# A change to a kernel

A Trainium2 kernel in Tile for eight cores. Each change is traced through the code before it is run; then its result is given, and at the end why.

## The reference

~~~python
import numpy as np
import jax
import jax.numpy as jnp
def _softmax(x, axis=-1):
    return jax.nn.softmax(x, axis=axis)
def _gelu(x):
    return jax.nn.gelu(x, approximate=True)
def _silu(x):
    return jax.nn.silu(x)
def _sigmoid(x):
    return jax.nn.sigmoid(x)
def _layernorm(x, axis=-1, eps=1e-05):
    m = jnp.mean(x, axis=axis, keepdims=True)
    v = jnp.var(x, axis=axis, keepdims=True)
    return (x - m) / jnp.sqrt(v + eps)
def _scatter_add(tgt, idx, src, axis=0):
    return tgt.at[idx].add(src)
def _segment_sum(src, seg, n):
    return jax.ops.segment_sum(src, seg, n)
kernel_name = 'mk_adj_resnorm_d2_adj_r2_282e44'
def setup_float32(seed: int=0):
    np.random.seed(seed)
    _w = jnp.asarray
    def _rec_inputs():
        import jax
        import jax.numpy as jnp
        _gk = jax.random.key(0)
        x = -0.0002928 + 1 * jax.random.normal(jax.random.fold_in(_gk, 1), (8, 1024, 128), jnp.float32)
        _a = jax.random.bernoulli(jax.random.fold_in(_gk, 2), 0.00390625, (1024, 1024))
        _a = jnp.logical_or(_a, jnp.swapaxes(_a, -1, -2))
        _a = jnp.logical_or(_a, jnp.eye(1024, dtype=bool))
        _af = _a.astype(jnp.float32)
        _af = _af * jax.random.uniform(jax.random.fold_in(_gk, 3), (1024, 1024), jnp.float32, 0.05, 1)
        adj = _af
        return (x, adj)
    x, adj = _rec_inputs()
    def _L0_gnn_setup():
        import jax, jax.numpy as jnp
        import numpy as np
        N = 2048
        NFEAT, NHID, NCLASS = (128, 256, 128)
        B = 4
        def _slconv(x, adj, S, W):
            support = jnp.einsum('bnf,fh->bnh', x, W)
            weighting = adj * S
            return jnp.einsum('nm,bmh->bnh', weighting, support)
        key = jax.random.key(0)
        ks = jax.random.split(key, 6)
        x = jax.random.normal(ks[0], (B, N, NFEAT), dtype=jnp.float32)
        adj = jax.random.uniform(ks[1], (N, N), dtype=jnp.float32)
        S = jnp.ones((N, N), dtype=jnp.float32)
        W1 = jax.random.normal(ks[2], (NFEAT, NHID), dtype=jnp.float32) / np.sqrt(NFEAT)
        W2 = jax.random.normal(ks[3], (NHID, 2 * NHID), dtype=jnp.float32) / np.sqrt(NHID)
        W3 = jax.random.normal(ks[4], (2 * NHID, NCLASS), dtype=jnp.float32) / np.sqrt(2 * NHID)
        return {'x': x, 'adj': adj, 'S': S, 'W1': W1, 'W2': W2, 'W3': W3}
    _L0_gnn_all = _L0_gnn_setup()
    _L0_gnn_in = {k: v for k, v in _L0_gnn_all.items() if k in ('W1', 'W2', 'W3')}
    del _L0_gnn_all
    def _L1_gnn_setup():
        import jax, jax.numpy as jnp
        import numpy as np
        B, T, D, H = (64, 1024, 128, 128)
        MAX_SKIP = 4
        def _lstm_last(Wih, Whh, bih, bhh, xs):
            N, _, Hd = xs.shape
            bias = bih + bhh
            def step(carry, x_t):
                h, c = carry
                g = x_t @ Wih.T + h @ Whh.T + bias
                i, f, gg, o = jnp.split(g, 4, axis=-1)
                c = jax.nn.sigmoid(f) * c + jax.nn.sigmoid(i) * jnp.tanh(gg)
                h = jax.nn.sigmoid(o) * jnp.tanh(c)
                return ((h, c), None)
            init = (jnp.zeros((N, Hd), xs.dtype), jnp.zeros((N, Hd), xs.dtype))
            (h_last, _), _ = jax.lax.scan(step, init, jnp.swapaxes(xs, 0, 1))
            return h_last
        key = jax.random.key(0)
        ks = jax.random.split(key, 8)
        s = 0.05
        x = jax.random.normal(ks[0], (B, T, D), jnp.float32)
        adj = jax.random.uniform(ks[1], (T, T), jnp.float32) / T
        Wg0 = jax.random.normal(ks[2], (D, H), jnp.float32) * s
        bg0 = jnp.zeros((H,), jnp.float32)
        Wg1 = jax.random.normal(ks[3], (H, H), jnp.float32) * s
        bg1 = jnp.zeros((H,), jnp.float32)
        Wih = jax.random.normal(ks[4], (MAX_SKIP, 4 * H, H), jnp.float32) * s
        Whh = jax.random.normal(ks[5], (MAX_SKIP, 4 * H, H), jnp.float32) * s
        bih = jax.random.normal(ks[6], (MAX_SKIP, 4 * H), jnp.float32) * s
        bhh = jax.random.normal(ks[7], (MAX_SKIP, 4 * H), jnp.float32) * s
        return dict(x=x, adj=adj, Wg0=Wg0, bg0=bg0, Wg1=Wg1, bg1=bg1, Wih=Wih, Whh=Whh, bih=bih, bhh=bhh)
    _L1_gnn_all = _L1_gnn_setup()
    _L1_gnn_in = {k: v for k, v in _L1_gnn_all.items() if k in ('Wg0', 'bg0', 'Wg1', 'bg1', 'Wih', 'Whh', 'bih', 'bhh')}
    del _L1_gnn_all
    return {'x': x, 'adj': adj, 'L0_gnn_W1': _L0_gnn_in['W1'], 'L0_gnn_W2': _L0_gnn_in['W2'], 'L0_gnn_W3': _L0_gnn_in['W3'], 'L1_gnn_Wg0': _L1_gnn_in['Wg0'], 'L1_gnn_bg0': _L1_gnn_in['bg0'], 'L1_gnn_Wg1': _L1_gnn_in['Wg1'], 'L1_gnn_bg1': _L1_gnn_in['bg1'], 'L1_gnn_Wih': _L1_gnn_in['Wih'], 'L1_gnn_Whh': _L1_gnn_in['Whh'], 'L1_gnn_bih': _L1_gnn_in['bih'], 'L1_gnn_bhh': _L1_gnn_in['bhh']}
def reference_float32(x, adj, L0_gnn_W1, L0_gnn_W2, L0_gnn_W3, L1_gnn_Wg0, L1_gnn_bg0, L1_gnn_Wg1, L1_gnn_bg1, L1_gnn_Wih, L1_gnn_Whh, L1_gnn_bih, L1_gnn_bhh):
    import jax
    import jax.numpy as jnp
    def _L0_gnn_ref(x, adj, S, W1, W2, W3):
        import jax, jax.numpy as jnp
        import numpy as np
        N = 2048
        NFEAT, NHID, NCLASS = (128, 256, 128)
        B = 4
        def _slconv(x, adj, S, W):
            support = jnp.einsum('bnf,fh->bnh', x, W)
            weighting = adj * S
            return jnp.einsum('nm,bmh->bnh', weighting, support)
        h = jax.nn.relu(_slconv(x, adj, S, W1))
        h = jax.nn.relu(_slconv(h, adj, S, W2))
        return _slconv(h, adj, S, W3)
    def _L1_gnn_ref(x, adj, Wg0, bg0, Wg1, bg1, Wih, Whh, bih, bhh):
        import jax, jax.numpy as jnp
        import numpy as np
        B, T, D, H = (64, 1024, 128, 128)
        MAX_SKIP = 4
        def _lstm_last(Wih, Whh, bih, bhh, xs):
            N, _, Hd = xs.shape
            bias = bih + bhh
            def step(carry, x_t):
                h, c = carry
                g = x_t @ Wih.T + h @ Whh.T + bias
                i, f, gg, o = jnp.split(g, 4, axis=-1)
                c = jax.nn.sigmoid(f) * c + jax.nn.sigmoid(i) * jnp.tanh(gg)
                h = jax.nn.sigmoid(o) * jnp.tanh(c)
                return ((h, c), None)
            init = (jnp.zeros((N, Hd), xs.dtype), jnp.zeros((N, Hd), xs.dtype))
            (h_last, _), _ = jax.lax.scan(step, init, jnp.swapaxes(xs, 0, 1))
            return h_last
        h = jax.nn.relu(jnp.einsum('ts,bsh->bth', adj, x @ Wg0 + bg0))
        h = jax.nn.relu(jnp.einsum('ts,bsh->bth', adj, h @ Wg1 + bg1))
        Bv, Tv, Hd = h.shape
        for p in range(1, MAX_SKIP + 1):
            nw = Tv // p
            wins = h[:, :nw * p, :].reshape(Bv * nw, p, Hd)
            last = _lstm_last(Wih[p - 1], Whh[p - 1], bih[p - 1], bhh[p - 1], wins)
            idx = jnp.arange(nw) * p + (p - 1)
            h = h.at[:, idx, :].set(last.reshape(Bv, nw, Hd))
        return h
    x = _layernorm(x + _L0_gnn_ref(x, adj, adj, L0_gnn_W1, L0_gnn_W2, L0_gnn_W3), axis=-1)
    x = _layernorm(x + _L1_gnn_ref(x, adj, L1_gnn_Wg0, L1_gnn_bg0, L1_gnn_Wg1, L1_gnn_bg1, L1_gnn_Wih, L1_gnn_Whh, L1_gnn_bih, L1_gnn_bhh), axis=-1)
    return x
_drawn_inputs = setup_float32
def setup_float32(seed=0):
    import zlib
    import numpy as np
    out = dict(_drawn_inputs(seed))
    spreads = {'L1_gnn_bg0': (0.0, 0.1), 'L1_gnn_bg1': (0.0, 0.487)}
    factors = {'L1_gnn_Whh': 8.0, 'L1_gnn_bih': 3.003, 'L1_gnn_bhh': 3.059}
    for name, (base, spread) in spreads.items():
        noise = np.random.default_rng([zlib.crc32(name.encode()), seed]).standard_normal(out[name].shape)
        drawn = base * np.exp(spread * noise) if base else spread * noise
        out[name] = jnp.asarray(drawn.astype(out[name].dtype))
    for name, factor in factors.items():
        out[name] = (out[name] * factor).astype(out[name].dtype)
    return out
def setup_inputs():
    return {k: jnp.asarray(v).astype(jnp.bfloat16) for k, v in setup_float32(0).items()}
def reference(**inputs):
    out = reference_float32(**{k: v.astype(jnp.float32) for k, v in inputs.items()})
    return jax.tree.map(lambda v: v.astype(jnp.bfloat16), out)
~~~

## The kernel

This version passes the check below.

~~~python
from contextlib import ExitStack
import concourse.bass as bass
import concourse.tile as tile
from concourse import mybir
from concourse.replica_groups import get_cc_xor_peer_info
ENG = mybir.EngineType
BF = mybir.dt.bfloat16
F32 = mybir.dt.float32
ACT = mybir.ActivationFunctionType
ALU = mybir.AluOpType
PSUM = bass.MemoryType.PSUM
P = 128
EPS = 1e-5
STREAMS = ((0, 384), (384, 768), (768, 1024))
GATES = (1, 0, 3, 2)
def input_shard_spec():
    return {"x": (("core_a", "core_b", "hbm"), None, None)}
def kernel(tc, ins, outs):
    nc = tc.nc
    out = outs[0]
    x, adj = ins["x"], ins["adj"]
    with (
        tc.tile_pool(name="const", bufs=1) as const,
        tc.tile_pool(name="work", bufs=2) as work,
        tc.tile_pool(name="cell", bufs=4) as cell,
    ):
        ones = const.tile([P, 512], BF, name="ones")
        nc.vector.memset(ones[:], 1.0)
        xs = const.tile([P, 8, P], BF, name="xs")
        for hf in range(2):
            nc.scalar.dma_start(
                out=xs[:, hf * 4:hf * 4 + 4, :], in_=x[0, hf * 512:hf * 512 + 512].rearrange("(t p) f -> p t f", p=P)
            )
        w1 = const.tile([P, 256], BF, name="w1")
        nc.scalar.dma_start(out=w1[:], in_=ins["L0_gnn_W1"][:, :])
        at = const.tile([P, 8, 1024], BF, name="at")
        wt = const.tile([P, 8, 1024], BF, name="wt")
        for nt in range(8):
            nc.sync.dma_start_transpose(
                out=at[:, :, nt * P:(nt + 1) * P], in_=adj[nt * P:(nt + 1) * P, :]
            )
        w2 = const.tile([P, 2, 512], BF, name="w2")
        nc.sync.dma_start(out=w2[:], in_=ins["L0_gnn_W2"].rearrange("(k p) h -> p k h", p=P))
        w3 = const.tile([P, 4, P], BF, name="w3")
        nc.sync.dma_start(out=w3[:], in_=ins["L0_gnn_W3"].rearrange("(k p) h -> p k h", p=P))
        wg = []
        for l in range(2):
            t = const.tile([P, P], BF, name=f"wg{l}")
            nc.sync.dma_start(out=t[:], in_=ins[f"L1_gnn_Wg{l}"][:, :])
            wg.append(t)
        bg0 = const.tile([P, P], BF, name="bg0")
        nc.sync.dma_start(out=bg0[:], in_=ins["L1_gnn_bg0"].rearrange("(o h) -> o h", o=1).to_broadcast([P, P]))
        bg1 = const.tile([P, P], BF, name="bg1")
        nc.gpsimd.memset(bg1[:], 0.0)
        nc.sync.dma_start(out=bg1[0:1, :], in_=ins["L1_gnn_bg1"].rearrange("(o h) -> o h", o=1))
        bg1_all = const.tile([P, P], BF, name="bg1_all")
        nc.sync.dma_start(out=bg1_all[:], in_=ins["L1_gnn_bg1"].rearrange("(o h) -> o h", o=1).to_broadcast([P, P]))
        wihT = const.tile([P, 1, 2048], BF, name="wihT")
        whhT = const.tile([P, 1, 1536], BF, name="whhT")
        nc.sync.dma_start_transpose(out=wihT[:], in_=ins["L1_gnn_Wih"].rearrange("s g h -> (s g) h"))
        nc.sync.dma_start_transpose(out=whhT[:], in_=ins["L1_gnn_Whh"][1:4].rearrange("s g h -> (s g) h"))
        bias = const.tile([P, 2048], BF, name="bias")
        nc.gpsimd.memset(bias[:], 0.0)
        nc.sync.dma_start(out=bias[0:1, :], in_=ins["L1_gnn_bih"].rearrange("(o s) g -> o (s g)", o=1))
        nc.sync.dma_start(out=bias[1:2, :], in_=ins["L1_gnn_bhh"].rearrange("(o s) g -> o (s g)", o=1))
        mhalf = const.tile([P, 8], F32, name="mhalf")
        nc.vector.memset(mhalf[:], -0.5)
        frac = const.tile([P, 1], BF, name="frac")
        nc.vector.memset(frac[:], 1.0 / P)
        ident = const.tile([P, P], BF, name="ident")
        nc.gpsimd.memset(ident[:], 1.0)
        nc.gpsimd.affine_select(
            out=ident[:], in_=ident[:], pattern=[[-1, P]], base=0, channel_multiplier=1,
            compare_op=ALU.is_equal, fill=0.0,
        )
        warm = work.tile([P, 1], BF, name="warm")
        nc.scalar.activation(warm[:], ones[:, 0:1], ACT.Sigmoid)
        mine = [const.tile([P, 2, P], BF, name=f"mine{i}") for i in range(5)]
        every = [const.tile([P, 8, 2, P], BF, name=f"every{i}") for i in range(5)]
        def centered(t, k, name):
            s = work.tile([P, k], F32, name="s" + name)
            for i in range(0, k, 2):
                nc.vector.tensor_reduce(
                    out=s[:, i:i + 2], in_=t[:, i:i + 2, :], axis=mybir.AxisListType.X, op=ALU.add, negate=True
                )
            nc.vector.tensor_scalar_mul(out=s[:], in0=s[:], scalar1=1.0 / P)
            c = const.tile([P, k, P], BF, name="c" + name)
            nc.gpsimd.tensor_tensor(
                out=c[:], in0=t[:], in1=s[:].rearrange("p (k o) -> p k o", o=1).to_broadcast([P, k, P]), op=ALU.add
            )
            return c
        yb = const.tile([P, 1024], BF, name="yb")
        sq = const.tile([P, 1024], BF, name="sq")
        u0 = const.tile([P, 8, P], BF, name="u0")
        rstd = const.tile([P, 8], F32, name="rstd")
        toss = const.tile([P, 2], F32, name="toss")
        h0T = const.tile([P, 1024], BF, name="h0T")
        u1 = const.tile([P, 8, P], BF, name="u1")
        x1T = const.tile([P, 1024], BF, name="x1T")
        epst = const.tile([P, 1], F32, name="epst")
        nc.vector.memset(epst[:], EPS)
        cmat = const.tile([P, P], BF, name="cmat")
        nc.gpsimd.tensor_scalar(out=cmat[:], in0=ident[:], scalar1=1.0 / P, scalar2=None, op0=ALU.subtract)
        H = const.tile([P, 1024], BF, name="H")
        last = const.tile([P, 256], BF, name="last")
        psum = ExitStack()
        banks = psum.enter_context(tc.tile_pool(name="banks", bufs=8, space=PSUM))
        if True:
            free = [banks.tile([P, 512], F32, name="bank") for _ in range(8)]
            a2p = [[free.pop(0) for nh in range(2)] for c in range(2)]
            def mm():
                free.append(free.pop(0))
                return free[-1]
            def take():
                return free.pop(0)
            ps = mm()
            for i in range(8):
                nc.tensor.matmul(ps[:], lhsT=ones[:, :P], rhs=ones[:], start=True, stop=True)
            h1 = const.tile([P, 8, 256], BF, name="h1")
            def layer2(i):
                for nh in range(i // 4 + 1):
                    hi = min(i + 1, nh * 4 + 4)
                    for c in range(2):
                        nc.tensor.matmul(
                            a2p[c][nh][:, :hi * P - nh * 512], lhsT=h1[:, i, c * P:(c + 1) * P],
                            rhs=wt[:, i, nh * 512:hi * P], start=i == nh * 4, stop=i == 7, skip_group_check=True,
                        )
                    if nh == i // 4:
                        for mt in range(i):
                            for c in range(2):
                                nc.tensor.matmul(
                                    a2p[c][nh][:, i * P - nh * 512:(i + 1) * P - nh * 512],
                                    lhsT=h1[:, mt, c * P:(c + 1) * P], rhs=wt[:, mt, i * P:(i + 1) * P],
                                    start=False, stop=False, skip_group_check=True,
                                )
            manual = ExitStack()
            manual.enter_context(tc.manual_schedule(engines={ENG.PE, ENG.Activation, ENG.DVE, ENG.Pool, ENG.SP}))
            a1s = [None] * 8
            def layer1(nt):
                ns = slice(nt * P, (nt + 1) * P)
                nc.vector.tensor_tensor(out=wt[:, :, ns], in0=at[:, :, ns], in1=at[:, :, ns], op=ALU.mult)
                ps = mm()
                for mt in range(8):
                    nc.tensor.matmul(ps[:, :P], lhsT=xs[:, mt, :], rhs=wt[:, mt, ns], start=mt == 0, stop=mt == 7)
                a1s[nt] = work.tile([P, P], BF, name="a1")
                nc.scalar.activation(a1s[nt][:], ps[:, :P], ACT.Copy)
            def expand1(nt):
                ps = mm()
                nc.tensor.matmul(ps[:, :256], lhsT=a1s[nt][:], rhs=w1[:], start=True, stop=True)
                nc.scalar.activation(h1[:, nt, :], ps[:, :256], ACT.Relu)
            for nt in range(8):
                layer1(nt)
                if nt:
                    expand1(nt - 1)
                if nt > 1:
                    layer2(nt - 2)
            expand1(7)
            layer2(6)
            layer2(7)
            xc = centered(xs, 8, "x")
            w3c = centered(w3, 4, "w")
            s3 = const.tile([P, 8, P], BF, name="s3")
            a2 = const.tile([P, 2, 1024], BF, name="a2")
            h2 = const.tile([P, 4, 1024], BF, name="h2")
            def evac_relu(eng, out, ps):
                if eng:
                    nc.vector.tensor_scalar_max(out=out, in0=ps, scalar1=0.0)
                else:
                    nc.scalar.activation(out, ps, ACT.Relu)
            def evac(eng, out, ps):
                if eng:
                    nc.vector.tensor_copy(out=out, in_=ps)
                else:
                    nc.scalar.activation(out, ps, ACT.Copy)
            def hidden(nh, hcs):
                ns = slice(nh * 512, nh * 512 + 512)
                for hc in hcs:
                    ps = mm()
                    for k in range(2):
                        nc.tensor.matmul(ps[:], lhsT=w2[:, k, hc * P:(hc + 1) * P], rhs=a2[:, k, ns], start=k == 0, stop=k == 1)
                    evac_relu(hc % 2, h2[:, hc, ns], ps[:])
            def support(nh):
                ps = mm()
                for q in range(4):
                    nt = nh * 4 + q
                    for k in range(4):
                        nc.tensor.matmul(
                            ps[:, q * P:(q + 1) * P], lhsT=h2[:, k, nt * P:(nt + 1) * P], rhs=w3c[:, k, :],
                            start=k == 0, stop=k == 3,
                        )
                evac(1 - nh, s3[:, nh * 4:nh * 4 + 4, :], ps[:].rearrange("p (a b) -> p a b", a=4))
            def aggregate(pt, lhs, w, lo, hi, mts, start=False):
                for mt in mts:
                    nc.tensor.matmul(
                        pt, lhsT=lhs[:, mt, :], rhs=w[:, mt, lo:hi], start=start and mt == 0, stop=mt == 7,
                        skip_group_check=True,
                    )
            for nh in range(2):
                for c in range(2):
                    evac(c, a2[:, c, nh * 512:nh * 512 + 512], a2p[c][nh][:])
            free += [t for pair in a2p for t in pair]
            hidden(0, range(4))
            hidden(1, range(4))
            support(0)
            support(1)
            nc.scalar.activation(toss[:, 0:1], s3[:, 4, 0:1], ACT.Sqrt, bias=epst[:], scale=0.0)
        yp = [None] * 4
        def third(nh, m0):
            for g in range(2):
                q = nh * 2 + g
                if m0 == 0:
                    yp[q] = mm()[:, :256]
                    for i in range(2):
                        nc.tensor.matmul(
                            yp[q][:, i * P:i * P + P], lhsT=xc[:, q * 2 + i, :], rhs=ident[:], start=i == 0, stop=False,
                            skip_group_check=True,
                        )
                aggregate(yp[q], s3, wt, q * 256, q * 256 + 256, range(m0, m0 + 4))
        def squares(q):
            nc.scalar.activation(sq[:, q * 256:q * 256 + 256], yp[q], ACT.Square)
        def plain(eng, q):
            evac(eng, yb[:, q * 256:q * 256 + 256], yp[q])
        def scale(nh):
            ts = slice(nh * 4, nh * 4 + 4)
            vp = mm()
            for q in range(4):
                lo = nh * 512 + q * P
                nc.tensor.matmul(vp[:, q:q + 1], lhsT=sq[:, lo:lo + P], rhs=frac[:], start=True, stop=True)
            nc.scalar.activation(rstd[:, ts], vp[:, :4], ACT.Sqrt, bias=epst[:])
            nc.vector.reciprocal(out=rstd[:, ts], in_=rstd[:, ts])
        def first_weights(nh):
            ps = mm()
            for q in range(4):
                lo = nh * 512 + q * P
                nc.tensor.matmul(ps[:, q * P:(q + 1) * P], lhsT=yb[:, lo:lo + P], rhs=wg[0][:], start=True, stop=True)
            for q in range(4):
                nt = nh * 4 + q
                nc.vector.scalar_tensor_tensor(
                    out=u0[:, nt, :], in0=ps[:, q * P:(q + 1) * P], scalar=rstd[:, nt:nt + 1], in1=bg0[:],
                    op0=ALU.mult, op1=ALU.add,
                )
        row = nc.dram_tensor("rstd_row", [1024], F32)
        rstd_all = const.tile([P, 1024], F32, name="rstd_all")
        def residual():
            nc.sync.dma_start(out=row[:].rearrange("(t p) -> p t", p=P), in_=rstd[:])
            nc.sync.dma_start(out=rstd_all[:], in_=row[:].rearrange("(o n) -> o n", o=1).to_broadcast([P, 1024]))
            nc.gpsimd.tensor_tensor(out=x1T[:], in0=yb[:], in1=rstd_all[:], op=ALU.mult)
        third(0, 0)
        third(0, 4)
        squares(0)
        plain(1, 1)
        squares(1)
        plain(1, 0)
        third(1, 0)
        scale(0)
        first_weights(0)
        third(1, 4)
        squares(2)
        squares(3)
        plain(0, 2)
        plain(1, 3)
        hp = [None] * 4
        def first(nh, m0, m1):
            for mt in range(m0, m1):
                for g in range(2):
                    q = nh * 2 + g
                    if mt == 0:
                        hp[q] = mm()[:, :256]
                    aggregate(hp[q], u0, at, q * 256, q * 256 + 256, (mt,), start=True)
        up = [None] * 4
        def second_bias(q):
            up[q] = mm()
            for i in range(2):
                nc.tensor.matmul(
                    up[q][:, i * P:i * P + P], lhsT=ones[:, :P], rhs=bg1[:], start=i == 0, stop=False,
                    skip_group_check=True,
                )
        def rectify(nh):
            for g in range(2):
                q = nh * 2 + g
                evac_relu(g, h0T[:, q * 256:q * 256 + 256], hp[q])
        def second_weights(nh):
            for g in range(2):
                q = nh * 2 + g
                plus = up[q] is None
                if plus:
                    up[q] = mm()
                for i in range(2):
                    nt = q * 2 + i
                    nc.tensor.matmul(
                        up[q][:, i * P:i * P + P], lhsT=h0T[:, nt * P:(nt + 1) * P], rhs=wg[1][:],
                        start=plus and i == 0, stop=True, skip_group_check=True,
                    )
                out, ps = u1[:, q * 2:q * 2 + 2, :], up[q][:, :256].rearrange("p (a b) -> p a b", a=2)
                if plus:
                    nc.vector.tensor_tensor(
                        out=out, in0=ps, in1=bg1_all[:].rearrange("p (o h) -> p o h", o=1).to_broadcast([P, 2, P]), op=ALU.add
                    )
                else:
                    evac(0, out, ps)
        first(0, 0, 4)
        scale(1)
        first_weights(1)
        residual()
        nc.scalar.activation(toss[:, 1:2], rstd[:, 4:5], ACT.Sigmoid)
        first(1, 0, 4)
        first(0, 4, 8)
        rectify(0)
        second_bias(1)
        first(1, 4, 7)
        second_weights(0)
        first(1, 7, 8)
        rectify(1)
        sp = [None] * 3
        def second(i, m0):
            lo, hi = STREAMS[i]
            if m0 == 0:
                sp[i] = take() if i == 2 else mm()
            aggregate(sp[i][:, :hi - lo], u1, at, lo, hi, range(m0, m0 + 4), start=m0 == 0)
        def settle(i, eng):
            lo, hi = STREAMS[i]
            evac_relu(eng, H[:, lo:hi], sp[i][:, :hi - lo])
        second(0, 0)
        second_weights(1)
        second(1, 0)
        slots = [(1, 0, q * 256, 256, {}) for q in range(4)]
        for p in (2, 3, 4):
            parts = STREAMS if p > 2 else [(q * 256, q * 256 + 256) for q in range(4)]
            states = [{} for _ in parts]
            slots += [(p, t, lo // p, hi // p - lo // p, st) for t in range(p) for (lo, hi), st in zip(parts, states)]
        last_slot = len(slots) - 1
        gate = [None] * len(slots)
        held = [None] * len(slots)
        tmp = [{} for _ in slots]
        def columns(i):
            p, t, w0, nw, _ = slots[i]
            return H[:, p * w0 + t:p * w0 + t + p * (nw - 1) + 1:p]
        def biases(i, first=True):
            p, t, w0, nw, _ = slots[i]
            if p == 1:
                held[i] = pair = [take() for _ in range(2)]
                view = pair[0].rearrange("p (a b) -> p a b", a=2)
                gate[i] = ([None, view[:, 0, :], view[:, 1, :], pair[1][:, :256]], view)
            else:
                held[i] = [take()]
                view = held[i][0].rearrange("p (a b) -> p a b", a=4)[:, :, :nw]
                gate[i] = ([view[:, s, :] for s in range(4)], view[:, 0 if t else 1:3, :])
            if first:
                for s in (0, 1, 2, 3)[t == 0:]:
                    bias_of(i, s)
        def bias_of(i, s):
            p, t, w0, nw, _ = slots[i]
            col = (p - 1) * 512 + GATES[s] * P
            nc.tensor.matmul(
                gate[i][0][s], lhsT=bias[:, col:col + P], rhs=ones[:, :nw], start=s == (t == 0) or (p == 1 and s == 3),
                stop=False, skip_group_check=True,
            )
        def inputs(i):
            p, t, w0, nw, _ = slots[i]
            late = held[i] is None
            if late:
                biases(i, False)
            for s in (0, 1, 2, 3)[t == 0:]:
                if late:
                    bias_of(i, s)
                col = (p - 1) * 512 + GATES[s] * P
                nc.tensor.matmul(
                    gate[i][0][s], lhsT=wihT[:, 0, col:col + P], rhs=columns(i), start=False, stop=t == 0,
                    skip_group_check=True,
                )
        def carried(i):
            p, t, w0, nw, st = slots[i]
            if t:
                for s in range(4):
                    col = (p - 2) * 512 + GATES[s] * P
                    nc.tensor.matmul(
                        gate[i][0][s], lhsT=whhT[:, 0, col:col + P], rhs=st["h"], start=False, stop=True,
                        skip_group_check=True,
                    )
        def gates(i):
            p, t, w0, nw, _ = slots[i]
            sg = tmp[i]["sg"] = cell.tile([P, 3, 256], BF, name="sg")
            gg = tmp[i]["gg"] = cell.tile([P, 256], BF, name="gg")
            nc.scalar.activation(sg[:, 0 if t else 1:3, :nw], gate[i][1], ACT.Sigmoid)
            nc.scalar.activation(gg[:, :nw], gate[i][0][3], ACT.Tanh)
            free.extend(held[i])
        def products(i):
            p, t, w0, nw, st = slots[i]
            sg, gg = tmp[i]["sg"], tmp[i]["gg"]
            c = tmp[i]["c"] = cell.tile([P, 256], BF, name="c")
            if t:
                fc = tmp[i]["fc"] = cell.tile([P, 256], BF, name="fc")
                ig = tmp[i]["ig"] = cell.tile([P, 256], BF, name="ig")
                nc.vector.tensor_tensor(out=fc[:, :nw], in0=sg[:, 0, :nw], in1=st["c"], op=ALU.mult)
                nc.vector.tensor_tensor(out=ig[:, :nw], in0=sg[:, 1, :nw], in1=gg[:, :nw], op=ALU.mult)
            else:
                nc.vector.tensor_tensor(out=c[:, :nw], in0=sg[:, 1, :nw], in1=gg[:, :nw], op=ALU.mult)
            st["c"] = c[:, :nw]
        def total(i):
            p, t, w0, nw, st = slots[i]
            if t:
                fc, ig = tmp[i]["fc"], tmp[i]["ig"]
                nc.vector.tensor_tensor(out=tmp[i]["c"][:, :nw], in0=fc[:, :nw], in1=ig[:, :nw], op=ALU.add)
        def squash(i):
            nw = slots[i][3]
            tmp[i]["tc"] = cell.tile([P, 256], BF, name="tc_")
            nc.scalar.activation(tmp[i]["tc"][:, :nw], tmp[i]["c"][:, :nw], ACT.Tanh)
        def output(i):
            p, t, w0, nw, st = slots[i]
            if t < p - 1:
                h = cell.tile([P, 256], BF, name="h")
                st["h"] = dst = h[:, :nw]
            else:
                dst = last[:, w0:w0 + nw] if p == 4 else columns(i)
            nc.vector.tensor_tensor(out=dst, in0=tmp[i]["sg"][:, 2, :nw], in1=tmp[i]["tc"][:, :nw], op=ALU.mult)
        zs, fin, mvs = [None] * 3, [None] * 6, [None] * 6
        def group(t, g):
            v = t[:].rearrange("p (a j q) -> p a q j", a=2, q=4)
            return v[:, :, 2, :] if g == 2 else v[:, g, 0:2, :]
        def quads(t, half):
            return t[:, half * 512:half * 512 + 512].rearrange("p (j q) -> p q j", q=4)
        def add_first(g):
            zs[g] = z = cell.tile([P, 2, 2, P], BF, name="z")
            nc.gpsimd.tensor_tensor(out=z[:, 0], in0=group(H, g), in1=group(x1T, g), op=ALU.add)
        def square_first(g):
            z = zs[g]
            nc.gpsimd.tensor_tensor(out=z[:, 1], in0=z[:, 0], in1=z[:, 0], op=ALU.mult)
        PARTS = ((0, 0), (96, 0), (160, 32))
        def rows_first(g):
            z = zs[g][:].rearrange("p a b c -> p a (b c)")
            ps = fin[g] = take().rearrange("p (a b) -> p a b", a=4)
            spans = [(w, 96) for w, _ in PARTS] if g == 2 else [(0, P), (P, P)]
            for r, (w, k) in enumerate(spans):
                nc.tensor.matmul(ps[:k, r, :], lhsT=z[:, 0, w:w + k], rhs=cmat[:], start=True, stop=True)
            for r, (w, k) in enumerate(spans):
                for i in range(2):
                    nc.tensor.matmul(ps[:k, 3, i * 4 + r:i * 4 + r + 1], lhsT=z[:, i, w:w + k], rhs=frac[:], start=True, stop=True)
        def variance_first(g):
            mvs[g] = cell.tile([P, 4], F32, name="mv")
            k, n = (96, 3) if g == 2 else (P, 2)
            mv, ps = mvs[g][:k, :n], fin[g][:k, 3]
            nc.vector.tensor_copy(out=mv, in_=ps[:, 0:n])
            yield
            nc.vector.tensor_tensor(out=mv, in0=mv, in1=ps[:, 0:n], op=ALU.mult)
            yield
            nc.vector.scalar_tensor_tensor(out=mv, in0=ps[:, 4:4 + n], scalar=EPS, in1=mv, op0=ALU.add, op1=ALU.subtract)
            yield
        def power(i, k):
            mv = mvs[i][:P if i < 2 else 96, :k]
            nc.gpsimd.tensor_tensor(out=mv, in0=mv, in1=mhalf[:P if i < 2 else 96, :k], op=ALU.pow)
        def scale_first(g):
            nc.vector.tensor_tensor(
                out=mine[g][:], in0=fin[g][:, 0:2, :],
                in1=mvs[g][:, :2].rearrange("p (a o) -> p a o", o=1).to_broadcast([P, 2, P]), op=ALU.mult,
            )
        def scale_third(k):
            out, ps, mv = mine[2 + k][:96, 0, :], fin[2][:96, k, :], mvs[2][:96, k:k + 1]
            nc.scalar.activation(out, ps, ACT.Copy, scale=mv)
        def rows_last(k):
            w = PARTS[k][0]
            ps = fin[3 + k] = take().rearrange("p (a b) -> p a b", a=4)
            nc.tensor.matmul(ps[:96, 0, :], lhsT=x1T[:, 4 * w + 3:4 * (w + 96):4], rhs=cmat[:], start=True, stop=False)
            nc.tensor.matmul(ps[:96, 0, :], lhsT=last[:, w:w + 96], rhs=cmat[:], start=False, stop=True)
        def variance_last(k):
            mvs[3 + k] = cell.tile([P, 4], F32, name="mv")
            mv = mvs[3 + k][:96, 0:1]
            st = cell.tile([P, 6], F32, name="st")
            ag = cell.tile([P, 2], F32, name="ag")
            nc.vector.bn_stats(out=st[:96], in_=fin[3 + k][:96, 0, :])
            yield
            nc.vector.bn_aggr(out=ag[:96], in_=st[:96])
            yield
            if k == 2:
                nc.scalar.activation(mv, ag[:96, 1:2], ACT.Sqrt, bias=epst[:96])
                nc.vector.reciprocal(out=mv, in_=mv)
            else:
                nc.vector.tensor_scalar_add(out=mv, in0=ag[:96, 1:2], scalar1=EPS)
            yield
        def scale_last(k):
            nc.vector.tensor_scalar_mul(out=mine[2 + k][:96, 1, :], in0=fin[3 + k][:96, 0, :], scalar1=mvs[3 + k][:96, 0:1])
        def dst(rk, i):
            t = out[rk].rearrange("r (w q) f -> w r q f", q=4)
            if i < 2:
                return t[i * P:i * P + P, :, 0:2]
            w, off = PARTS[i - 2]
            return t[w + off:w + 96, :, 2:4]
        def rows(i):
            return slice(0, P) if i < 2 else slice(PARTS[i - 2][1], 96)
        def keep(i):
            nc.sync.dma_start(out=dst(slice(0, 1), i)[:, 0], in_=mine[i][rows(i)])
        def send(i, engines=(ENG.Pool,), store=()):
            for arm in tc.SwitchCoreId(list(engines)):
                rk = arm.logical % 8
                if rk == 0:
                    if i == 0:
                        cc.wait_entry_barrier(synchronizes=[t[:] for t in every])
                    for j in store:
                        cc.wait_inc(cc.sems[j], 80, acquire=[every[j][rows(j), 1:8]])
                        nc.sync.dma_start(out=dst(slice(1, 8), j), in_=every[j][rows(j), 1:8])
                else:
                    peer = get_cc_xor_peer_info(arm.logical, rk, node_id_4=arm.node_id_4)
                    cc.remote_dma(
                        every[i][rows(i), rk], mine[i][rows(i)], remote_sem=cc.sems[i], pid=peer.peer_pid,
                        routing_id=peer.peer_routing_id, dma_engine_mask=peer.peer_dma_mask, local_sem=cc.sems[5 + i],
                    )
                    if i == 4:
                        for j in range(5):
                            cc.wait_inc(
                                cc.sems[5 + j], bin(peer.peer_dma_mask).count("1"), acquire_for_writing=[mine[j][:]],
                                block_collective=True,
                            )
        second(0, 4)
        settle(0, 1)
        second(1, 4)
        settle(1, 0)
        inputs(0)
        inputs(1)
        inputs(2)
        second(2, 0)
        second(2, 4)
        v = [variance_first(g) for g in range(3)]
        w = [variance_last(k) for k in range(3)]
        final = ExitStack()
        order = [0, 1, 2, 4, 3, 5, 6, 8, 7] + list(range(9, len(slots)))
        early = {10: [12, 13, 14], 11: [15], 12: [16, 17], 19: [21, 22, 23], 20: [24], 21: [25, 26]}
        behind = {1: [4], 2: [3], 4: [5], 3: [6, 8], 5: [9], 6: [7], 8: [10], 7: [11],
                  10: [12], 11: [13], 12: [14], 13: [15], 14: [16, 17], 15: [18], 16: [19], 17: [20],
                  19: [21], 20: [22], 21: [23], 22: [24], 23: [25, 26], 24: [27], 25: [28], 26: [29], 27: [30], 28: [31],
                  29: [32]}
        ready = set()
        def carry(i):
            if i not in ready:
                ready.add(i)
                carried(i)
        for n, i in enumerate(order):
            carry(i)
            gates(i)
            products(i)
            if i == last_slot:
                rows_last(0)
                next(w[0])
            vs = {24: v[0], 25: v[1], 30: v[2]}.get(i)
            if i:
                squash(order[n - 1])
                if vs:
                    next(vs)
                output(order[n - 1])
                if vs:
                    next(vs)
            total(i)
            if i == last_slot:
                next(w[0])
                next(w[0])
                power(3, 1)
            if i == 1:
                settle(2, 1)
                free.extend(sp[2:])
            if vs:
                next(vs)
            if i in (26, 27):
                scale_first(i - 26)
            if i in behind:
                carry(order[n + 1])
            for j in early.get(i, ()):
                biases(j)
            for j in behind.get(i, ()):
                inputs(j)
            if i == 20:
                cc = final.enter_context(
                    tc.collective(replica_groups=[list(range(8))], shared_outs=[t[:] for t in every], sems=10)
                )
                add_first(0)
                square_first(0)
            if i == 21:
                add_first(1)
                square_first(1)
            if i == 23:
                rows_first(0)
            if i == 24:
                power(0, 2)
                rows_first(1)
            if i == 25:
                power(1, 2)
            if i == 26:
                keep(0)
                send(0, (ENG.Pool, ENG.SP), (0,))
                add_first(2)
            if i == 27:
                keep(1)
                send(1, (ENG.Pool, ENG.SP), (1,))
                square_first(2)
            if i == 29:
                rows_first(2)
            if i == 30:
                power(2, 3)
            if i == 32:
                rows_last(1)
        scale_third(0)
        scale_third(1)
        squash(last_slot)
        output(last_slot)
        rows_last(2)
        next(w[1])
        next(w[1])
        next(w[1])
        power(4, 1)
        scale_last(0)
        keep(2)
        send(2)
        next(w[2])
        next(w[2])
        scale_last(1)
        keep(3)
        send(3)
        next(w[2])
        scale_third(2)
        scale_last(2)
        keep(4)
        send(4, (ENG.Pool, ENG.SP), (2, 3, 4))
        final.close()
        manual.close()
        psum.close()
~~~

## The check

Each version is built for the chip and then run in the instruction-level simulator with its race detector on. The run must end, and the outputs must be finite and agree with the reference within bounds. A version can fail by a data race, a semaphore race, a deadlock, NaN or inf, wrong values, a read of memory that it has not written, or a refusal by the build. The simulator fills memory that was never written with NaN and refuses most reads of bytes that still belong to an earlier tile. Tile gives a tile its slot at its first write; tiles of one tag take their slots in the order in which the code first writes them, while other ready work may be reordered; a deadlock over slots is found when the kernel is built.

## Change 1, to the kernel above

~~~diff
--- before.py
+++ after.py
@@ -485,7 +485,7 @@
             w, off = PARTS[i - 2]
             return t[w + off:w + 96, :, 2:4]
         def rows(i):
-            return slice(0, P) if i < 2 else slice(PARTS[i - 2][1], 96)
+            return slice(0, P) if i < 2 else (slice(0, 96) if i < 4 else slice(0, 64))
         def keep(i):
             nc.sync.dma_start(out=dst(slice(0, 1), i)[:, 0], in_=mine[i][rows(i)])
         def send(i, engines=(ENG.Pool,), store=()):
~~~

### Trace

1. The diff has one hunk. `rows(i)` returned `slice(PARTS[i - 2][1], 96)` for `i >= 2`. It now returns `slice(0, 96)` for `i` of 2 and 3, and `slice(0, 64)` for `i = 4`. Its callers are `keep(i)`, the remote DMA and the storing arm in `send`. The tiles touched are `mine[2..4]` and `every[2..4]`, and through them the DRAM output. No tag, bank, semaphore or pool changes.

2. Values by index. `PARTS = ((0, 0), (96, 0), (160, 32))`.
 - `i = 0, 1`: `slice(0, 128)`, unchanged.
 - `i = 2`: was `slice(0, 96)`, now `slice(0, 96)`, the same.
 - `i = 3`: was `slice(0, 96)`, now the same.
 - `i = 4`: was `slice(32, 96)`, now `slice(0, 64)`. The count stays at 64 and the start moves from 32 to 0.
 Only part 4 can behave differently.

3. Do the shapes still agree for `i = 4`? `dst` takes `w, off = 160, 32` and returns `t[192:256, :, 2:4]`, so 64 rows, rank dim, 2, 128. `mine[4][0:64]` is 64 by 2 by 128, and `every[4][0:64, 1:8]` is 64 by 7 by 2 by 128. Both match, so no shape refusal arises.

4. Are partitions 0 to 31 of `mine[4]` written before `keep(4)` and `send(4)`? `scale_third(2)` writes `mine[4][:96, 0, :]` and `scale_last(2)` writes `mine[4][:96, 1, :]`, both before `keep(4)` in code order. Partitions 0:64 in both halves are therefore filled. Their sources are filled too: `rows_first(2)` writes `ps[:96, r, :]` for r of 0 to 2, and `rows_last(2)` writes `ps[:96, 0, :]`. No unwritten memory is read.

5. Does the receiver read what was sent? The sender writes `every[i][rows(i), rk]` from `mine[i][rows(i)]`; the storing arm acquires and reads `every[j][rows(j), 1:8]`. All three use the same function, so with `j = 4` the partitions are 0:64 on both sides. Slots 1 to 7 are filled by peers, and slot 0 is not read. This closes on the shared call.

6. Do the semaphore counts move? `cc.wait_inc(cc.sems[j], 80, ...)` is used for parts of 128, 96 and 64 partitions alike. The local count comes from `bin(peer.peer_dma_mask).count("1")`, which depends on the mask alone. The transfer still has 64 partitions, with the same 512 bytes of each. The start partition enters neither count, so the waits are met as before. The trailing acquisition `acquire_for_writing=[mine[j][:]]` covers the whole tile.

7. What does partition k of `mine[4]` hold? For half 0, `rows_first(2)` uses `spans = [(w, 96) for w, _ in PARTS]`, whose r = 2 entry is w = 160. The matmul has `lhsT=z[:, 0, 160:256]`, so output partition k is window 160 + k, with q = 2. Since `group(H, 2)` gives `v[:, :, 2, :]`, column 160 + k is node 4(160 + k) + 2.
 For half 1, `rows_last(2)` uses `x1T[:, 643:1024:4]` and `last[:, 160:256]`, so partition k is node 4(160 + k) + 3.

8. Where does partition k land? The first element of `dst(…, 4)` is window 192, so slice element j goes to window 192 + j.
 - Old slice: j = 0 is partition 32, window 160 + 32 = 192. It agrees; j = 63 is partition 95, window 255.
 - New slice: j = 0 is partition 0, which holds window 160, yet it is stored to window 192. A middle trip, j = 31, holds 191 and goes to 223. The last, j = 63, holds 223 and goes to 255.
 Every row is off by 32 windows, which is 128 nodes.

9. Is the error hidden by another store? `dst(…, 2)` covers windows 0:96 and `dst(…, 3)` covers 96:192. Windows 192:256 at q = 2, 3 are written by part 4 alone; parts 0 and 1 write q = 0, 1. Nothing repairs them. For each graph, 64 windows times 2 nodes, 128 of 1024 output rows, carry another node's normalised row. These rows come from `x1T` and H columns of different nodes with randomly drawn features, so they differ at order one, while remaining finite.

10. Could something fail sooner? The DMAs read and write within their tiles, start at partition 0, and reach disjoint DRAM rows, so no new overlap or race is seen. The Trainium skill's DMA page takes partitions from dim 0, which this slice respects.

11. The build and run should complete with ordered transfers, and the comparison should reject rows at windows 192 to 255, q 2 and 3, on every schedule. Wrong values is the single and certain fault.

Verdict before the run: it gives wrong values (chance of passing: 2 in 100).

### Result

The version gave wrong values.

~~~text
AssertionError: relative error 2.263303e-01 > 2e-2
assert 0.22633030501940188 < 0.02
~~~

## Trying a fix

Steps 7 and 8 found this fault: the relative error of 2.263303e-01 against the bound 2e-2 fits 128 misplaced rows per graph. A repair can put windows 192 to 255 on partitions 0 to 63 in `rows_first(2)` and `rows_last(2)`, with all 96 PSUM rows still written.

~~~diff
--- before.py
+++ after.py
@@ -430,8 +430,11 @@
             z = zs[g][:].rearrange("p a b c -> p a (b c)")
             ps = fin[g] = take().rearrange("p (a b) -> p a b", a=4)
-            spans = [(w, 96) for w, _ in PARTS] if g == 2 else [(0, P), (P, P)]
-            for r, (w, k) in enumerate(spans):
+            spans = [(0, 0, P), (1, P, P)]
+            if g == 2:
+                spans = [(r, w, 96) for r, (w, _) in enumerate(PARTS)]
+                spans += [(r, w + off, 96 - off) for r, (w, off) in enumerate(PARTS) if off]
+            for r, w, k in spans:
                 nc.tensor.matmul(ps[:k, r, :], lhsT=z[:, 0, w:w + k], rhs=cmat[:], start=True, stop=True)
-            for r, (w, k) in enumerate(spans):
+            for r, w, k in spans:
                 for i in range(2):
                     nc.tensor.matmul(ps[:k, 3, i * 4 + r:i * 4 + r + 1], lhsT=z[:, i, w:w + k], rhs=frac[:], start=True, stop=True)
@@ -458,8 +461,9 @@
             nc.scalar.activation(out, ps, ACT.Copy, scale=mv)
         def rows_last(k):
-            w = PARTS[k][0]
+            w, off = PARTS[k]
             ps = fin[3 + k] = take().rearrange("p (a b) -> p a b", a=4)
-            nc.tensor.matmul(ps[:96, 0, :], lhsT=x1T[:, 4 * w + 3:4 * (w + 96):4], rhs=cmat[:], start=True, stop=False)
-            nc.tensor.matmul(ps[:96, 0, :], lhsT=last[:, w:w + 96], rhs=cmat[:], start=False, stop=True)
+            for lo, n in [(w, 96)] + ([(w + off, 96 - off)] if off else []):
+                nc.tensor.matmul(ps[:n, 0, :], lhsT=x1T[:, 4 * lo + 3:4 * (lo + n):4], rhs=cmat[:], start=True, stop=False)
+                nc.tensor.matmul(ps[:n, 0, :], lhsT=last[:, lo:lo + n], rhs=cmat[:], start=False, stop=True)
         def variance_last(k):
             mvs[3 + k] = cell.tile([P, 4], F32, name="mv")
~~~

After the 96-row matmuls, a second set overwrites rows 0 to 63 with windows 192 to 255, statistics included, so `mine[4][0:64]` matches `dst`. Rows 64 to 95 keep finite values that are never sent. The slice `771:1024:4` has 64 columns. Each group is closed before the next starts, and `start=True` overwrites. No bank, slot or semaphore count changes. The remaining risk is an objection to rewriting those PSUM rows, which the eight warm-up matmuls already do. Chance of passing: 92 in 100.

The patched version passed the check.

The run confirms that the patched version passes the check; it was not run on a chip. The patch cures the fault and keeps `slice(0, 64)`. It gives up nothing of the change, but adds five matmuls for part 4. "all 96 PSUM rows still written" is one way only: the readers could instead take 64 rows of part 4, in `variance_first`, `power` (for the third column of `mvs[2]`), `scale_third`, `variance_last` and `scale_last`.

## Why change 1 failed

The deciding rule comes from the code: a source slice and the destination slice it feeds must begin at the same window. Before the change, `rows(4)` skipped the same `off` of `PARTS` that `dst` skips, and that protected `keep(4)`, the remote DMA and the store from `every[4]` alike. Shapes and counts hold no such check. The same plain indexing would put wrong rows on a chip too, though that was not run.

The trace in hindsight. The forecast was right. Step 8 decided it, on the mapping set out in step 7, and step 9 closed the only escape, that another store might repair the rows. The two runs settle the doubts of steps 3 to 6 and 10: the build accepted the shapes, the run reached the comparison, and the patched version passed with the same `rows`. One slip stands in step 9: it gives `x1T` and H columns as the source of all these rows, but the q = 3 rows come from `x1T` and `last`, as `rows_last(2)` shows; the verdict does not turn on it. The patched version bears the mapping out: it moves the windows under the new slice, and it passes.

To carry over. When a source slice is changed next to a destination slice that has its own offset, work out which row the first and last source partition hold and which row each lands on; equal lengths prove nothing about alignment.
